# A change to a kernel

A Trainium2 kernel in raw Bass. Each change is traced through the code before it is run; then its result is given, and at the end why.

## The inputs

From the reference program:

~~~python
kernel_name = 'mk_recurrent_d1_jaxref_r8_8e566e'
~~~

The reference program's inputs, by name, type and shape:

~~~text
L0_attn_inputs: float32 [8, 512, 128]
L0_attn_W_qkv: float32 [128, 4096]
L0_attn_W_out: float32 [2048, 128]
L0_ffn_gate_w: float32 [128, 8]
L0_ffn_gate_b: float32 [8]
L0_ffn_w1: float32 [8, 128, 512]
L0_ffn_b1: float32 [8, 512]
L0_ffn_w2: float32 [8, 512, 128]
L0_ffn_b2: float32 [8, 128]
~~~

## The kernel

This version passes the check below. Parts that the changes do not touch are left out, as marked.

~~~python
from contextlib import ExitStack
import numpy as np
import concourse.bass as bass
from concourse import mybir
F32 = mybir.dt.float32
F16 = mybir.dt.float16
U32 = mybir.dt.uint32
BF16 = mybir.dt.bfloat16
ALU = mybir.AluOpType
ACT = mybir.ActivationFunctionType
AX_X = mybir.AxisListType.X
P = 128
NB, SEQ, D = 8, 512, 128
TOK = NB * SEQ
NT = TOK // P
QT = SEQ // P
E, FF = 8, 512
FC = FF // P
HQ, HKV, DH = 32, 16, 64
WS = 64.0
# ... lines 21 to 27 left out
SLOTS = 2
GB = SLOTS * NG
BODIES = NB * HKV // SLOTS
HALF = BODIES // 2
BLK = 256
BT = BLK // P
NBLK = (2 * TOK + E * (BLK - 1)) // BLK
LOAD, STEP, PARTS = 2, 4, 2
WORD = 8
# ... lines 37 to 40 left out
UNROLL = 2
# ... lines 42 to 115 left out
def build(nc, x, w_qkv, w_out, gate_w, gate_b, w1, b1, w2, b2, out):
    slopes = [float(s) for s in alibi_slopes()]
    ctx = ExitStack()
    with ctx:
# ... lines 120 to 123 left out
        X = sb("X", [P, NT, D], F32)
# ... lines 125 to 142 left out
        wo_hi = sb("wo_hi", [P, HKV, D], F16)
        wo_lo = sb("wo_lo", [P, HKV, D], F16)
        mix = sb("mix", [P, NT, D], F32)
        att = sb("att", [P, NT, D], F32)
        b2_row = sb("b2_row", [P, E, D], F16)
# ... lines 148 to 159 left out
        top = sb("top", [P, 8, NT], F32)
        tri32 = sb("tri32", [P, P], F32)
        tri = sb("tri", [P, P], F16)
        chosen = sb("chosen", [P, NT + 1, E], F16)
        ecmp = sb("ecmp", [P, E, E], F32)
        per_e = sb("per_e", [P, 4, E], F32)
        slot_f = sb("slot_f", [P, 2, NT], F32)
        slot_of = sb("slot_of", [P, 2, NT], U32)
        slot_bits = sb("slot_bits", [P, 2, 2, NT], U32)
        blk_f = sb("blk_f", [P, NBLK], F32)
        eights = sb("eights", [1, NBLK // WORD, WORD], F32)
        word_f = sb("word_f", [1, NBLK // WORD], F32)
        blk_word = sb("blk_word", [1, NBLK // WORD], U32)
# ... lines 173 to 185 left out
        scratch, block_no, steps = (route[:, 6 * NT * E + a:6 * NT * E + b].rearrange("p (x y) -> p x y", y=y) for a, b, y in (
# ... lines 187 to 189 left out
        wo_in = wx_hi32[:, E * FC * D - E * D - HKV * D:E * FC * D - E * D]
# ... lines 191 to 194 left out
        SHIFT = ((0, 32), (64, 96))
# ... lines 196 to 198 left out
        V_HI, V_LO = 2, 4 + SLOTS * DH
# ... lines 200 to 203 left out
        rden = sb("rden", [P, SLOTS, 2, QT], F32)
# ... lines 205 to 214 left out
        y_sb = piece(8).rearrange("p (k t d) -> p k t d", k=2, t=BT)
        slot_x = nc.dram_tensor("slot_x", (NBLK * BLK, 2 * D), F16).ap()
        slot_y = nc.dram_tensor("slot_y", (NBLK * BLK, D), F32).ap()
        outs = ctx.enter_context(nc.psum_tensor("outs", [P, 1024], F32))
# ... lines 219 to 225 stand in the diff
            gated0 gated1 gated2 rd0 rd1 nrm0 nrm1 op acc ta0 ta1 ah0 ah1 al0 al1 rows
            turnc crow0 crow1 copied
            qst0 qst1 kst0 kst1 scales
            qmm0 qmm1 qh0 qh1 ql0 ql1 kmm kh kl vmm vh vl
            fin0 fin1 fin2 outd""".split()
        s = {n: sem("s_" + n) for n in names}
        for step in ("scored", "exp", "lo", "valued"):
# ... lines 233 to 241 left out
        def need(eng, name, value):
            if not (isinstance(value, int) and value <= 0):
                eng.wait_ge(s[name], value)
        def group_done(eng, step, n, u):
            need(eng, f"{step}{u % NG}", n * SLOTS + u // NG + 1)
        def slot_scored(eng, n, sl):
            group_done(eng, "scored", n, sl * NG + NG - 1)
        bodies_of_half = [0, HALF]
        def one_window(engine_name, tasks, w, lo, hi, phase, late=(), part=None):
            table = ORDER[lo // HALF][engine_name]
            for name, off, at in table:
                n = w + off
                if name[0] not in tasks or name == "O0" and n in late or (isinstance(w, int) and not lo <= n < hi):
                    continue
                if isinstance(w, int) and n == lo and name in AHEAD[engine_name]:
                    continue
                if part is not None and at * part[1] // 100 != part[0]:
                    continue
# ... lines 260 to 269 stand in the diff
                tasks[name[0]](lo, lo % UNROLL, int(name[1:]))
        def enter_bodies(engine_name, tasks, lo, hi):
            bodies_of_half[:] = lo, hi
            for w in (lo - 2, lo - 1):
                one_window(engine_name, tasks, w, lo, hi, w)
        def run_bodies(eng, engine_name, tasks, lo, hi):
            start, end = lo + (max(TWICE) + UNROLL if lo == 0 else 2 * UNROLL), hi - UNROLL
            for w in range(lo, start):
                one_window(engine_name, tasks, w, lo, hi, w)
            with eng.Fori(start // UNROLL, end // UNROLL) as i_:
                for c in range(UNROLL):
                    one_window(engine_name, tasks, i_ * UNROLL + c, lo, hi, c)
            for w in range(end, hi):
                one_window(engine_name, tasks, w, lo, hi, w)
        def leave_bodies(engine_name, tasks, lo, hi, late=()):
# ... lines 285 to 288 left out
        def begin_half(engine_name, tasks, lo, hi, b):
# ... lines 290 to 292 left out
            for i, name in enumerate(names):
                if i == b:
                    tasks[name[0]](lo, lo % UNROLL, int(name[1:]))
            b -= len(AHEAD["PE"])
            each = (blocks - len(AHEAD["PE"])) // 2
            if b >= 0:
                one_window(engine_name, tasks, lo - 2 + b // each, lo, hi, lo + b // each, part=(b % each, each))
        def block_done(eng, step, j, c):
            need(eng, step, j * STEP + c + 1)
        def store_done(eng, j, c):
            need(eng, f"ystore{c % 2}", (j * (STEP // 2) + c // 2 + 1) * 16)
        def fill_part(j, c, g):
            return ((j - FILL_FROM) * STEP + c) * PARTS + g
        stage_of = [stage[:, i, :] for i in range(NSTG)]
        SPLITS = [
# ... lines 308 to 316 stand in the diff
        def wx_chunk(w, n):
            return w[:, bass.ds(n, 1), :, :].rearrange("p g a d -> p (g a d)")
        def split_hi(i):
            name, src, hi, _ = SPLITS[i]
            nc.scalar.wait_ge(s[name], 16)
            nc.scalar.activation(hi, src, ACT.Copy, scale=WS).then_inc(s["whi"], 1)
        def split_lo(i):
            _, src, hi, lo = SPLITS[i]
# ... lines 325 to 332 stand in the diff
            return a.unsqueeze(2).to_broadcast([P, NT, E])
        ev = eidx[:, :].unsqueeze(1).to_broadcast([P, NT, E])
        RANK = E * FC
        M_ps, S_ps, O_ps, G_ps = ps[0:2], ps[2:4], ps[4:6], ps[6:8]
        def bank_of(name):
            users_of = G_USERS[bodies_of_half[0] // HALF]
            return next(G_ps[b] for b, users in enumerate(users_of) if name in [user for user, _ in users])
        def bank_free(n, name):
            users = next(users for users in G_USERS[bodies_of_half[0] // HALF] if name in [user for user, _ in users])
            i = [user for user, _ in users].index(name)
            for back in range(1, len(users) + 1):
                user, off = users[i - back]
                body = n + off - users[i][1] - (1 if back > i else 0)
                if isinstance(body, int) and not bodies_of_half[0] <= body < bodies_of_half[1]:
                    continue
                last_reader = {"Q0": "ql0", "Q1": "ql1", "K0": "kl", "V0": "vl", "O0": "acc", "C0": f"crow{SLOTS - 1}"}[user]
                need(nc.tensor, last_reader, body + 1)
                return
        LAST = NT - QT
        PIECES = [(0, LAST // 2), (LAST // 2, LAST), (LAST, NT)]
        def out_chunk(v, c):
            t0, t1 = PIECES[c]
            return v[:, t0:t1, :].rearrange("p t d -> p (t d)")
        def finish(eng, c):
            need(eng, "silu", c + 1)
            eng.wait_ge(s["acc"], BODIES if c == 2 else BODIES - PAIRS)
            eng.wait_ge(s["xend"], 64)
            a, g, xx = (out_chunk(v, c) for v in (att, mix, X))
# ... lines 361 to 367 stand in the diff
            if n < FIRST_SENT:
                return []
            t = n - FIRST_SENT + len([b for b in TWICE if b <= n])
            more = [(t - 1, UNROLL, TWICE.index(n))] if n in TWICE else []
            return more + [(t, n % UNROLL, (n - FIRST_SENT) // UNROLL)]
# ... lines 373 to 377 left out
        def v_bank():
            return bank_of("V0")[:, :].rearrange("p (t c) -> p t c", t=QT)
# ... lines 380 to 395 left out
        def _(sp):
# ... lines 397 to 404 left out
            sp.dma_start(gw[:, 0:E], gate_w).then_inc(s["sm"], 16)
            sp.dma_start(gb[:, :], gate_b.rearrange("(a e) -> a e", a=1).to_broadcast([P, E])).then_inc(s["sm"], 16)
            sp.dma_start(b1_in[:, :], b1.rearrange("e (c p) -> (e c) p", p=P)).then_inc(s["sm"], 16)
            for r in (0, 32):
                sp.dma_start(b2_in[r:r + 1, :], b2.rearrange("(a e) d -> a (e d)", a=1)).then_inc(s["sm"], 16)
            sp.dma_start(wo_in.rearrange("p (j d) -> p j d", d=D),
                         w_out.rearrange("(j p) d -> p j d", p=P)).then_inc(s["wo"], 16)
# ... lines 412 to 414 left out
            def stack_queries(n, _, sl):
# ... lines 416 to 419 left out
                for h in range(2):
                    hi, lo = (q_raw[sl][DH * h:DH * h + DH, part, :] for part in range(2))
                    sp.dma_start(q_st[sl][h][0:DH, :, :], hi.unsqueeze(1).to_broadcast([DH, 2, SEQ]))\
                      .then_inc(s[f"qst{sl}"], 16)
                    sp.dma_start(q_st[sl][h][DH:2 * DH, 0, :], lo).then_inc(s[f"qst{sl}"], 16)
            def stack_keys(n, par, sl):
# ... lines 426 to 430 left out
                hi, to = raw[:, 0, :], k_st[par][sl]
                sp.dma_start(to[DH:2 * DH, 0, :], hi).then_inc(s[f"kst{sl}"], 16)
# ... lines 433 to 450 left out
            sp.wait_ge(s["attz"], 1)
# ... lines 452 to 472 left out
            for at in range(UNROLL):
                sp.wait_ge(s[f"sent{at}"], (HALF - FIRST_SENT) // UNROLL * 32)
            sp.wait_ge(s[f"sent{UNROLL}"], len(TWICE) * 32)
# ... lines 476 to 494 left out
            for c, (t0, t1) in enumerate(PIECES):
                sp.wait_ge(s[f"fin{c}"], 1)
                sp.dma_start(ot[:, t0:t1, :], X[:, t0:t1, :]).then_inc(s["outd"], 16)
            sp.wait_ge(s["outd"], 16 * len(PIECES))
        @block.gpsimd
        def _(pool):
# ... lines 501 to 507 left out
            pool.affine_select(out=kmask[:, :], in_=kmask[:, :], compare_op=ALU.is_ge, fill=-BIG,
                               base=SEQ - P, pattern=[[-1, SEQ]], channel_multiplier=1).then_inc(s["consts"], 1)
# ... lines 510 to 513 left out
            def row(ins):
                nonlocal rows
                rows += 1
                ins.then_inc(s["rows"], 1)
# ... lines 518 to 540 left out
            pool.iota(eidx[:, :], [[1, E]], base=0, channel_multiplier=0,
                      allow_small_or_imprecise_dtypes=True).then_inc(s["consts"], 1)
            pool.memset(b2_row[:, :, :], 0.0).then_inc(s["consts"], 1)
            pool.memset(ones[:, :], 1.0).then_inc(s["consts"], 1)
# ... lines 545 to 551 left out
            for i in range(WORD):
                pool.memset(eights[:, :, i:i + 1], float(E ** i))
            pool.memset(chosen[:, NT, :], 0.0).then_inc(s["consts"], 1)
            pool.iota(steps[:, :, :], [[0, E], [BLK, TOK // BLK]], base=0, channel_multiplier=0,
                      allow_small_or_imprecise_dtypes=True).then_inc(s["consts"], 1)
            pool.iota(ecmp[:, :, :], [[1, E], [-1, E]], base=0, channel_multiplier=0,
                      allow_small_or_imprecise_dtypes=True).then_inc(s["consts"], 1)
            pool.iota(block_no[:, :, :], [[1, NBLK], [0, E]], base=0, channel_multiplier=0,
                      allow_small_or_imprecise_dtypes=True).then_inc(s["consts"], 1)
            pool.memset(tri32[:, :], 1.0).then_inc(s["small"], 1)
            pool.wait_ge(s["small"], 3)
            pool.affine_select(out=tri32[:, :], in_=tri32[:, :], compare_op=ALU.is_ge, fill=0.0,
                               base=-1, pattern=[[1, P]], channel_multiplier=-1).then_inc(s["small"], 1)
# ... lines 565 to 585 stand in the diff
                for t, at, used in sent_with(n, par):
                    if isinstance(t, int) and (t, k) == (0, 0):
                        pool.wait_ge(s["routed"], 1)
                        pool.wait_ge(s["zeros"], 16 * ZERO_DMAS)
                    need(pool, f"sent{at}", used * 32)
                    if k == 0:
                        pool.wait_ge(s["rhi"], t + 1)
                        pool.tensor_tensor(row_now[at][:, D:2 * D], mix[:, bass.ds(t, 1), :].rearrange("p a d -> p (a d)"),
                                           row_now[at][:, 0:D], ALU.subtract).then_inc(s["ready0"], 1)
# ... lines 595 to 615 left out
            def lo_part(n, _, u):
                group_done(pool, "exp", n, u)
                r = u % NG
                pool.tensor_tensor(t_lo[r], t_p[r], upper(t_p[r]), ALU.subtract).then_inc(s[f"lo{u % NG}"], 1)
            def weights_lo(n, _par, _):
                pool.wait_ge(s["w_hi"], n + 1)
                pool.tensor_tensor(wx_chunk(wx_lo, n), wx_raw[:, :, :].rearrange("p a d -> p (a d)"),
                                   wx_chunk(wx_hi, n), ALU.subtract).then_inc(s["w_lo"], 1)
            def add_expert(n, par, _):
                t = n - HALF
                for k in range(2):
                    pool.wait_ge(s[f"weighed{k}"], t + 1)
                m = mix[:, bass.ds(t, 1), :].rearrange("p a d -> p (a d)")
# ... lines 629 to 635 stand in the diff
            fetches = {"L": lo_part, "I": fetch_ready, "D": fetch, "G": add_expert}
            enter_bodies("POOL", fetches, HALF, BODIES)
            run_bodies(pool, "POOL", fetches, HALF, BODIES)
            leave_bodies("POOL", fetches, HALF, BODIES)
            finish(pool, 0)
        @block.tensor
        def _(pe):
# ... lines 643 to 646 left out
            def turn_inputs(q):
                for t in range(q * QT, (q + 1) * QT):
                    if q == 0 or t % 2 == 0:
                        pe.wait_ge(s["xnD"], t + 1 if q == 0 else QT + (t - QT) // 2 + 1)
                    else:
                        pe.wait_ge(s["xnA"], (t - QT) // 2 + 1)
                    mm = pe.transpose(x_bank(q)[:, (t % QT) * P:(t % QT + 1) * P], mix[:, t, :], ident[:, :])
                mm.then_inc(s["xtr"], 1)
            def queries(n, _, sl):
                bank_free(n, f"Q{sl}")
                if isinstance(n, int) and n == 0:
                    pe.wait_ge(s["wlo"], Q_PART + 1)
# ... lines 659 to 662 left out
            def keys(n, _par, _):
                bank_free(n, "K0")
                if isinstance(n, int) and n == 0:
                    pe.wait_ge(s["wlo"], K_PART + 1)
                    pe.wait_ge(s["xlo"], 1)
# ... lines 668 to 671 left out
            def vals(n, _par, _):
                bank_free(n, "V0")
                if isinstance(n, int) and n == 0:
                    pe.wait_ge(s["wlo"], V_PART + 1)
# ... lines 676 to 678 left out
                for t in range(QT):
                    tok = slice(t * P, (t + 1) * P)
                    mm = three(bank_of("V0")[:, tok], x_hi[:, tok], x_lo[:, tok], wv_hi[:, w], wv_lo[:, w])
                mm.then_inc(s["vmm"], 1)
            def rough(n, par, j):
# ... lines 684 to 691 left out
                if isinstance(n, int) and n == 0 and j == 0:
                    pe.wait_ge(s["xlo"], NB)
                for i, c0 in ROUNDS[r]:
                    w = (i + 1) * P
                    for h in range(2):
                        head = slice(DH * h, DH * h + DH)
                        mm = pe.matmul(M_ps[h][:, c0:c0 + w], q_raw[sl][head, 0, i * P:(i + 1) * P],
                                       k_st[par][sl][head, 0, 0:w], start=True, stop=True)
                mm.then_inc(s[f"rough{sl}"], 1)
            def turn_shifts(n, par, _):
# ... lines 702 to 705 left out
                for i in range(QT):
                    mm = pe.matmul(bank_of("C0")[:, i * P:(i + 1) * P], spread[par][:, i, :], ident16[:, :],
                                   start=True, stop=True)
                mm.then_inc(s["turnc"], 1)
# ... lines 710 to 731 left out
            def values(n, par, u):
# ... lines 733 to 740 left out
                lo = slice(V_LO + sl * DH, V_LO + (sl + 1) * DH)
                for h, kt, c0 in GROUPS[r]:
# ... lines 743 to 745 left out
                    for i in range(kt, QT):
                        d = O_ps[h][:, i * (DH + 1):(i + 1) * (DH + 1)]
                        c = slice(c0 + (i - kt) * P, c0 + (i - kt + 1) * P)
# ... lines 749 to 751 left out
                        pe.matmul(d[:, OUT_COL[sl]:OUT_COL[sl] + DH], p_hi, v[:, lo], start=False, stop=False,
                                  skip_group_check=True)
                        mm = pe.matmul(d, t_lo[r][:, c], v[:, with_one], start=False,
                                       stop=(closes and i == QT - 1), skip_group_check=True)
# ... lines 756 to 761 stand in the diff
                    for t in range(QT):
                        tok = slice(t * P, (t + 1) * P)
                        mm = three(bank_of("O0")[:, tok], aT[par][sl][:, tok],
                                   aT[par][sl][:, (QT + t) * P:(QT + t + 1) * P],
                                   wo_hi[:, j, :].rearrange("p a d -> p (a d)"),
                                   wo_lo[:, j, :].rearrange("p a d -> p (a d)"),
                                   start=(sl == 0 and t == 0), stop=(sl == SLOTS - 1), shared_bank=True)
                mm.then_inc(s["op"], 1)
# ... lines 770 to 772 left out
            turn_inputs(0)
            bodies_of_half[:] = 0, HALF
            keys(0, 0, 0)
            queries(0, 0, 0)
            queries(0, 0, 1)
# ... lines 778 to 798 stand in the diff
                rank = ps[4][:, RANK:RANK + (NT + 1) * E]
                pe.matmul(rank, tri[:, :], chosen[:, :, :].rearrange("p t e -> p (t e)"), start=True, stop=False,
                          skip_group_check=True)
                for t in range(NT):
                    mm = pe.matmul(rank[:, (t + 1) * E:].rearrange("p (t e) -> p t e", e=E), ones[:, :],
# ... lines 804 to 811 stand in the diff
            pe.wait_ge(s["w_lo"], HALF)
            def hidden(j, c, e, g):
                if g == 0:
                    need(pe, f"xload{c // LOAD % 2}", (j + c // STEP + 1) * 16)
# ... lines 816 to 818 left out
                for i in range(FC // PARTS):
                    w = bass.ds(e * FC + g * (FC // PARTS) + i, 1)
                    mm = three(S_ps[g][:, i * BLK:(i + 1) * BLK].rearrange("p (k q) -> p k q", k=BT),
                               wx_hi[:, w, 0, :].rearrange("p a d -> p (a d)"),
                               wx_lo[:, w, 0, :].rearrange("p a d -> p (a d)"), x_hi, x_lo)
                mm.then_inc(s[f"hmm{g}"], 1)
            def down(j, c, e, g):
# ... lines 826 to 832 left out
                for f in range(g * (FC // PARTS), (g + 1) * (FC // PARTS)):
                    w = bass.ds(e * FC + f, 1)
                    for t in range(BT):
                        cols = slice(f * BLK + t * P, f * BLK + (t + 1) * P)
                        mm = three(y[:, t * D:(t + 1) * D], h_hi[:, c % 2, cols], h_lo[:, c % 2, cols],
# ... lines 838 to 840 left out
                if g == PARTS - 1:
                    mm.then_inc(s["ymm"], 1)
# ... lines 843 to 846 left out
            def number(b):
                if b % WORD == 0:
                    pe.reg_load(word[b // WORD % 2], blk_word[0:1, b // WORD:b // WORD + 1])
                pe.reg_alu(expert[b % 4], word[b // WORD % 2], 3 * (b % WORD), ALU.logical_shift_right)
                pe.reg_alu(expert[b % 4], expert[b % 4], E - 1, ALU.bitwise_and)
            def step_of(j, c, g):
                b = j * STEP + c
                if b + 1 < NBLK:
                    hidden(j, c + 1, expert_of(b + 1), g)
# ... lines 856 to 861 stand in the diff
                hidden(0, 0, expert_of(0), g)
            for sl in range(SLOTS):
                pe.wait_ge(s[f"al{sl}"], HALF)
# ... lines 865 to 886 left out
            for g in range(PARTS):
                pe.wait_ge(s[f"gelu{g}"], NBLK)
            pe.wait_ge(s["yout"], NBLK)
# ... lines 890 to 892 left out
        def _(act):
            def roots(k, t0, t1):
                act.wait_ge(s["var"], k + 1)
                act.activation(rs[:, 1, t0:t1], rs[:, 0, t0:t1], ACT.Sqrt).then_inc(s["rstd"], 1)
            def turned_hi(q):
                act.wait_ge(s["xtr"], q + 1)
                act.copy(xT_hi[:, q * SEQ:(q + 1) * SEQ], x_bank(q)).then_inc(s["xhi"], 1)
            def norm_odd(q):
                for t in range(q * QT + 1, (q + 1) * QT, 2):
                    act.activation(mix[:, t, :], X[:, t, :], ACT.Identity, bias=rs[:, 4, t:t + 1],
                                   scale=rs[:, 2, t:t + 1]).then_inc(s["xnA"], 1)
            def q_hi(n, _, sl):
# ... lines 905 to 907 left out
                act.activation(q_raw[sl][:, 0, :], bank_of(f"Q{sl}")[:, :], ACT.Copy,
                               scale=qscale[:, kv_head(n, sl)]).then_inc(s[f"qh{sl}"], 1)
# ... lines 910 to 915 left out
            def v_hi_part(n, par, _):
                act.wait_ge(s["vmm"], n + 1)
                group_done(act, "valued", n - 2, GB - 1)
                act.activation(v_sp[par][:, :, V_HI:V_HI + SLOTS * DH], v_bank(),
                               ACT.Copy, scale=1.0 / WS).then_inc(s["vh"], 1)
            def gates(c):
                g = out_chunk(mix, c)
                act.activation(g, g, ACT.Silu).then_inc(s["silu"], 1)
            def out_hi(n, _, sl):
                final = isinstance(n, int) and (n, sl) == (BODIES - 1, 1)
                if final:
                    act.wait_ge(s["added"], NT)
# ... lines 928 to 931 left out
                if isinstance(n, int) and (n, sl) == (HALF, 0):
                    for k in range(2):
                        act.wait_ge(s[f"ystore{k}"], NBLK // 2 * 16)
# ... lines 935 to 937 left out
            def shifts(n, _, sl):
                act.wait_ge(s["turnc"], n + 1)
                group_done(act, "scored", n - 1, sl * NG + NG - 1)
                for h in range(2):
                    ins = act.copy(q_st[sl][h][DH:DH + 1, 1, :], bank_of("C0")[SHIFT[sl][h]:SHIFT[sl][h] + 1, :])
                ins.then_inc(s[f"crow{sl}"], 1)
            def exponentials(n, _, u):
# ... lines 945 to 949 left out
                for h, c0, c1 in parts:
                    e = act.activation(t_p[r][:, c0:c1], S_ps[u % 2][:, c0:c1], ACT.Exp,
                                       scale=slope[:, bass.ds(pair_index(n) * 2 * SLOTS + sl * 2 + h, 1)])
                e.then_inc(s[f"exp{r}"], 1)
            def weigh(n, par, k):
# ... lines 955 to 958 left out
                act.activation(to, y, ACT.Copy, scale=top[:, 6 + k, bass.ds(t, 1)]).then_inc(s[f"weighed{k}"], 1)
            def weights_hi(n, _par, _):
# ... lines 961 to 963 left out
                act.activation(raw, raw, ACT.Copy, scale=WS).then_inc(s["w_hi"], 1)
            def send_hi(n, par, _):
# ... lines 966 to 974 left out
            split_hi(Q_PART)
            bodies_of_half[:] = 0, HALF
            act.wait_ge(s["wlo"], V_PART + 1)
# ... lines 978 to 982 left out
            roots(1, QT, NT)
            act.preload_act_table(ACT.Exp)
            act.wait_ge(s["norm"], 1)
            norm_odd(1)
            for q in range(1, NB):
# ... lines 988 to 1006 stand in the diff
            def number(b):
                if b % WORD == 0:
                    act.reg_load(word[b // WORD % 2], blk_word[0:1, b // WORD:b // WORD + 1])
                act.reg_alu(expert[b % 2], word[b // WORD % 2], 3 * (b % WORD), ALU.logical_shift_right)
                act.reg_alu(expert[b % 2], expert[b % 2], E - 1, ALU.bitwise_and)
            def gelus(j, c, g):
# ... lines 1013 to 1015 left out
                for i in range(FC // PARTS):
                    f = g * (FC // PARTS) + i
                    ins = act.activation(h32[:, c % 2, f * BLK:(f + 1) * BLK], S_ps[g][:, i * BLK:(i + 1) * BLK],
                                         ACT.Gelu, bias=b1T[:, bass.ds(e * FC + f, 1)], scale=1.0 / WS)
                ins.then_inc(s[f"gelu{g}"], 1)
                if g == 0 and j * STEP + c + 1 < NBLK:
                    number(j * STEP + c + 1)
            def outputs(j, c):
                block_done(act, "ymm", j, c)
# ... lines 1025 to 1030 stand in the diff
                    gelus(0, c, g)
                if c == 1:
                    act.wait_ge(s["ta0"], HALF * 16)
                if c > 0:
# ... lines 1035 to 1054 left out
        def _(dve):
            nvec = 0
            def small(ins):
                nonlocal nvec
                nvec += 1
                ins.then_inc(s["stat"], 1)
                dve.wait_ge(s["stat"], nvec)
            for h in range(HQ):
                rows = slice(64 * (h % 2), 64 * (h % 2) + 64)
                dve.memset(qscale[rows, h // 2:h // 2 + 1], DH ** -0.5 / WS / slopes[h]).then_inc(s["scales"], 1)
            def statistics(t0, t1):
                nonlocal nvec
                for t in range(t0, t1):
                    dve.wait_ge(s[f"x{t // 8}"], 16)
                    dve.bn_stats(stats[:, t, :], X[:, t, :]).then_inc(s["stat"], 1)
                    nvec += 1
            def scales_of(k, t0, t1):
                dve.wait_ge(s["stat"], nvec)
                for t in range(t0, t1):
                    ins = dve.bn_aggr(mv[:, t, :], stats[:, t, :])
                small(ins)
                r = [rs[:, i, t0:t1] for i in range(5)]
                dve.tensor_scalar(r[0], mv[:, t0:t1, 1], EPS, None, ALU.add).then_inc(s["var"], 1)
                dve.wait_ge(s["rstd"], k + 1)
                small(dve.reciprocal(r[2], r[1]))
                small(dve.tensor_tensor(r[3], r[2], r[2], ALU.mult))
                small(dve.tensor_tensor(r[3], r[3], r[0], ALU.mult))
                small(dve.tensor_scalar(r[3], r[3], -0.5, 1.5, ALU.mult, ALU.add))
                small(dve.tensor_tensor(r[2], r[2], r[3], ALU.mult))
                if k == 1:
                    dve.scalar_tensor_tensor(out=r[4], in0=mv[:, t0:t1, 0], scalar=-1.0, in1=r[2], op0=ALU.mult,
                                             op1=ALU.mult).then_inc(s["norm"], 1)
            def norm_tiles(tiles):
                for t in tiles:
                    dve.tensor_scalar(mix[:, t, :], X[:, t, :], mv[:, t, 0:1], rs[:, 2, t:t + 1],
                                      ALU.subtract, ALU.mult).then_inc(s["xnD"], 1)
            def turned_lo(q):
# ... lines 1092 to 1103 stand in the diff
                    dve.wait_ge(s["gate"], 1)
# ... lines 1105 to 1158 stand in the diff
                                            ALU.logical_shift_left))
# ... lines 1160 to 1165 stand in the diff
                dve.nop(nofuse=True)
                if j < 2:
                    need(dve, "turnc", n - UNROLL + 1)
                    dve.nop(nofuse=True)
                for i, c0 in ROUNDS[r]:
                    w = (i + 1) * P
                    ins = dve.tensor_tensor_reduce(
                        junk[h][:, c0:c0 + w], M_ps[h][:, c0:c0 + w], kmask[:, SEQ - w:SEQ], -1.0 / 1024, 3e38,
                        ALU.add, ALU.min, spread[par][:, i, SHIFT[sl][h]:SHIFT[sl][h] + 1])
                ins.then_inc(s[f"peak{sl}{h}"], 1)
            def q_lo(n, _, sl):
                dve.wait_ge(s[f"qh{sl}"], n + 1)
                dve.scalar_tensor_tensor(
                    out=q_raw[sl][:, 1, :], in0=bank_of(f"Q{sl}")[:, :], scalar=qscale[:, kv_head(n, sl)],
                    in1=q_raw[sl][:, 0, :], op0=ALU.mult, op1=ALU.subtract).then_inc(s[f"ql{sl}"], 1)
# ... lines 1181 to 1185 left out
            def v_lo_part(n, par, _):
                dve.wait_ge(s["vh"], n + 1)
                dve.scalar_tensor_tensor(
                    out=v_sp[par][:, :, V_LO:VW], in0=v_bank(),
                    scalar=1.0 / WS, in1=v_sp[par][:, :, V_HI:V_HI + SLOTS * DH],
                    op0=ALU.mult, op1=ALU.subtract).then_inc(s["vl"], 1)
            def out_lo(n, _, sl):
                dve.wait_ge(s[f"ah{sl}"], n + 1)
                dve.tensor_tensor(by_head(a16[sl][:, SEQ:2 * SEQ]), values_of(sl), by_head(a16[sl][:, 0:SEQ]),
                                  ALU.subtract).then_inc(s[f"al{sl}"], 1)
            def normalise(n, _, sl):
                group_done(dve, "valued", n, sl * NG + NG - 1)
                dve.reciprocal(rden[:, sl, :, :], sums[:, :, :, DEN_COL[sl]]).then_inc(s[f"rd{sl}"], 1)
# ... lines 1199 to 1202 left out
            def accumulate(n, _par, _):
# ... lines 1204 to 1207 left out
                dve.scalar_tensor_tensor(out=a, in0=bank_of("O0")[:, :], scalar=1.0 / WS, in1=a, op0=ALU.mult,
                                         op1=ALU.add).then_inc(s["acc"], 1)
# ... lines 1210 to 1222 left out
            statistics(2 * QT, 4 * QT)
            q_lo(0, 0, 0)
            statistics(4 * QT, NT)
            q_lo(0, 0, 1)
            scales_of(1, QT, NT)
            v_lo_part(0, 0, 0)
            norm_tiles(range(QT, 2 * QT, 2))
            for q in range(1, NB):
                if q + 1 < NB:
                    norm_tiles(range((q + 1) * QT, (q + 2) * QT, 2))
                if q == 2:
                    dve.wait_ge(s["sm"], 80)
                    small(dve.tensor_scalar(gw[:, E:2 * E], gw[:, 0:E], WS, None, ALU.mult))
                    small(dve.tensor_copy(gw16[:, 0, :], gw[:, E:2 * E]))
# ... lines 1237 to 1246 stand in the diff
            def parts(j, c, g):
                cols = slice(g * HID // PARTS, (g + 1) * HID // PARTS)
                block_done(dve, f"gelu{g}", j, c)
                block_done(dve, "ymm", j, c - 2)
                dve.tensor_copy(h_hi[:, c % 2, cols], h32[:, c % 2, cols]).then_inc(s["hhi"], 1)
                dve.wait_ge(s["hhi"], (j * STEP + c) * PARTS + g + 1)
                dve.tensor_tensor(h_lo[:, c % 2, cols], h32[:, c % 2, cols], h_hi[:, c % 2, cols], ALU.subtract)                   .then_inc(s[f"hlo{g}"], 1)
# ... lines 1254 to 1289 left out
~~~

## The check

Each version is built for the chip and then run in the instruction-level simulator with its race detector on. The run must end, and the outputs must be finite and agree with the reference within bounds. A version can fail by a data race, a semaphore race, a deadlock, NaN or inf, wrong values, a read of memory that it has not written, or a refusal by the build. The simulator fills memory that was never written with NaN and refuses most reads of bytes that still belong to an earlier tile.

## Change 1, to the kernel above

~~~diff
--- before.py
+++ after.py
@@ -219,7 +219,7 @@
         ps = [ctx.enter_context(nc.psum_tensor(f"ps{i}", [P, 512], F32))[:, :] if i not in (4, 5)
               else outs[:, (i - 4) * 512:(i - 3) * 512] for i in range(8)]
         names = """x0 x1 x2 x3 wq0 wq1 wo sm ident consts small
-            stat rstd norm xnD xnA xtr xhi xlo b1tr b1 gate gate_w whi wlo attz var topexp gap silu
+            stat rstd norm xnD xnA xtr xhi xlo b1tr b1 gate gate_w whi wlo wo_hi wo_lo numbered attz var topexp gap silu
             picked ranked kept routed zeros ready0 ready1 rhi sent0 sent1 sent2 got00 got01 got10 got11 weighed0 weighed1 added
             w_in w_hi w_lo xend
             xload0 xload1 hmm0 hmm1 gelu0 gelu1 hhi hlo0 hlo1 ymm yout ystore0 ystore1
@@ -260,10 +260,12 @@
                 tasks[name[0]](n, (phase + off) % UNROLL, int(name[1:]))
                 if "Y" in tasks and isinstance(n, int) and (name, n) in FIRST_ONES[engine_name]:
                     tasks["Y"](FIRST_ONES[engine_name].index((name, n)))
-        FIRST_ONES = {"DVE": [("B1", 0), ("B3", 0), ("B5", 0), ("B3", 1), ("B5", 1), ("N0", 0), ("B3", 2), ("B5", 2),
-                              ("N0", 1), ("B3", 3), ("B5", 3)],
-                      "PE": [("V0", 1)], "ACT": [("E4", 0)]}
-        CHOICES = 3
+        FIRST_ONES = {"DVE": [("B1", 0), ("B3", 0), ("B5", 0), ("B7", 0), ("B9", 0), ("B11", 0),
+                              ("B3", 1), ("B5", 1), ("B7", 1), ("B9", 1), ("N0", 0), ("B11", 1),
+                              ("N0", 4), ("N0", 6), ("N0", 8)],
+                      "PE": [("C0", 0)], "ACT": [("C1", 0)],
+                      "POOL": [("L1", 0), ("L3", 0), ("L5", 0), ("L7", 0), ("L9", 0), ("L1", 1), ("L4", 1), ("L6", 1), ("L9", 1)]}
+        CHOICES = 6
         def go_ahead(engine_name, tasks, lo, hi):
             bodies_of_half[:] = lo, hi
             for name in AHEAD[engine_name]:
@@ -308,9 +310,9 @@
             ("wq1", stage_of[1][:, 0:HKV * DH], wk_hi[:, :], wk_lo[:, :]),
             ("wq1", stage_of[1][:, HKV * DH:CH], wv_hi[:, :], wv_lo[:, :]),
             ("wq0", stage_of[0], wq_hi[:, :], wq_lo[:, :]),
-            ("wo", wo_in, wo_hi[:, :, :].rearrange("p j d -> p (j d)"), wo_lo[:, :, :].rearrange("p j d -> p (j d)")),
         ]
-        K_PART, V_PART, Q_PART, O_PART = range(len(SPLITS))
+        K_PART, V_PART, Q_PART = range(len(SPLITS))
+        O_STEPS = 4
         ZERO = NBLK * BLK // P * 2 * D
         ZERO_ROW = NT * 2 * D
         ZERO_DMAS = -(-ZERO // ZERO_ROW)
@@ -325,8 +327,6 @@
             nc.vector.wait_ge(s["whi"], i + 1)
             nc.vector.scalar_tensor_tensor(out=lo, in0=src, scalar=WS, in1=hi, op0=ALU.mult, op1=ALU.subtract)\
                 .then_inc(s["wlo"], 1)
-        def weights_split(eng):
-            eng.wait_ge(s["wlo"], len(SPLITS))
         L, t1, one1, L2, one2, cw = (lg[:, i, :, :] for i in range(6))
         rank_of, total_of = L, t1[:, 0, :]
         def over_e(a):
@@ -361,7 +361,7 @@
             eng.tensor_tensor(a, a, g, ALU.mult).then_inc(s[f"gated{c}"], 1)
             eng.wait_ge(s[f"gated{c}"], 1)
             eng.tensor_tensor(xx, xx, a, ALU.add).then_inc(s[f"fin{c}"], 1)
-        FIRST_SENT, TWICE = 4, (7, 10, 13, 16)
+        FIRST_SENT, TWICE = 2, (5, 8)
         def sent_with(n, par):
             if not isinstance(n, int):
                 return [(n, par, (n - FIRST_SENT) // UNROLL)]
@@ -565,21 +565,32 @@
             pool.wait_ge(s["small"], 4)
             pool.tensor_copy(tri[:, :], tri32[:, :]).then_inc(s["consts"], 1)
             pool.memset(att[:, :, :], 0.0).then_inc(s["attz"], 1)
-            pool.wait_ge(s["sm"], 80)
-            pool.wait_ge(s["consts"], 9)
             b2v = b2_in[:, :].rearrange("p (e d) -> p e d", d=D)
-            done = 4
-            def in_turn(ins):
-                nonlocal done
-                done += 1
+            def in_between(k):
+                if k < O_STEPS:
+                    c = slice(k * HKV * D // O_STEPS, (k + 1) * HKV * D // O_STEPS)
+                    hi, lo = (w[:, :, :].rearrange("p j d -> p (j d)")[:, c] for w in (wo_hi, wo_lo))
+                    pool.wait_ge(s["wo_hi"], 1)
+                    pool.tensor_tensor(lo, wo_in[:, c], hi, ALU.subtract).then_inc(s["wo_lo"], 1)
+                    return
+                k -= O_STEPS
+                if k == 0:
+                    pool.wait_ge(s["sm"], 80)
+                    pool.wait_ge(s["consts"], 9)
+                row = 32 * (k % 4 // 2)
+                v = b2v[row:row + 1]
+                pool.wait_ge(s["small"], 4 + k)
+                name, body = FIRST_ONES["POOL"][k + O_STEPS]
+                group_done(pool, "lo", body, int(name[1:]))
+                if k == 4:
+                    lo = b2_row[32:33, :, :]
+                    ins = pool.tensor_tensor(lo, b2v[32:33], lo, ALU.subtract)
+                elif k % 2 == 0:
+                    ins = pool.tensor_scalar(v, v, WS, 1.0, ALU.mult, ALU.mult)
+                else:
+                    ins = pool.tensor_copy(b2_row[row:row + 1, :, :], v)
                 ins.then_inc(s["small"], 1)
-                pool.wait_ge(s["small"], done)
-            for row in (0, 32):
-                v = b2v[row:row + 1]
-                in_turn(pool.tensor_scalar(v, v, WS, 1.0, ALU.mult, ALU.mult))
-                in_turn(pool.tensor_copy(b2_row[row:row + 1, :, :], v))
-            lo = b2_row[32:33, :, :]
-            in_turn(pool.tensor_tensor(lo, b2v[32:33], lo, ALU.subtract))
+                pool.wait_ge(s["small"], 5 + k)
             def indices(t, k, par):
                 pool.tensor_copy(slot_now[k][par][:, :], slot_of[:, k, bass.ds(t, 1)]).then_inc(s[f"ready{k}"], 1)
             def send_ready(n, par, k):
@@ -629,7 +640,7 @@
                 pool.tensor_tensor(m, m, y_now[1][par][:, :], ALU.add).then_inc(s["added"], 1)
             sends = {"L": lo_part, "I": send_ready, "D": send, "W": weights_lo}
             enter_bodies("POOL", sends, 0, HALF)
-            run_bodies(pool, "POOL", sends, 0, HALF)
+            run_bodies(pool, "POOL", {**sends, "Y": in_between}, 0, HALF)
             leave_bodies("POOL", sends, 0, HALF)
             for k in range(2):
                 pool.wait_ge(s[f"ystore{k}"], NBLK // 2 * 16)
@@ -756,6 +767,8 @@
                 mm.then_inc(s[f"valued{u % NG}"], 1)
             def project(n, par, _):
                 bank_free(n, "O0")
+                if isinstance(n, int) and n == 0:
+                    pe.wait_ge(s["wo_lo"], O_STEPS)
                 for sl in range(SLOTS):
                     need(pe, f"ta{sl}", (n + 1) * 16)
                     j = bass.ds(pair_index(n) * SLOTS + sl, 1)
@@ -778,21 +791,29 @@
             vals(0, 0, 0)
             pe.wait_ge(s["sm"], 80)
             pe.transpose(ps[4][:, 0:E * FC], b1_in[:, :], ident[0:E * FC, 0:E * FC]).then_inc(s["b1tr"], 1)
-            for q in range(1, NB):
-                if q > 4:
-                    pe.wait_ge(s["xlo"], q - 3)
-                turn_inputs(q)
-            pe.wait_ge(s["gate_w"], 1)
-            pe.wait_ge(s["xlo"], NB)
-            for t in range(NT):
+            def gate_products(q):
+                pe.wait_ge(s["xlo"], q + 1)
+                for t in range(q * QT, (q + 1) * QT):
+                    gate_product(t)
+            def gate_product(t):
                 d = ps[5][:, t * E:(t + 1) * E]
                 tok = slice(t * P, (t + 1) * P)
                 pe.matmul(d, xT_hi[:, tok], gw16[:, 0, :], start=True, stop=False)
                 pe.matmul(d, xT_hi[:, tok], gw16[:, 1, :], start=False, stop=False)
                 pe.matmul(d, xT_lo[:, tok], gw16[:, 1, :], start=False, stop=False)
                 mm = pe.matmul(d, xT_lo[:, tok], gw16[:, 0, :], start=False, stop=True)
-            mm.then_inc(s["gate"], 1)
-            enter_bodies("PE", tasks, 0, HALF)
+                if t == NT - 1:
+                    mm.then_inc(s["gate"], 1)
+            for q in range(1, NB):
+                if q > 4:
+                    pe.wait_ge(s["xlo"], q - 3)
+                turn_inputs(q)
+                if q == 4:
+                    pe.wait_ge(s["gate_w"], 1)
+                if q >= 4:
+                    gate_products(q - 4)
+            for q in range(NB - 4, NB):
+                gate_products(q)
             def ranks(_):
                 pe.wait_ge(s["picked"], 1)
                 pe.wait_ge(s["b1"], 1)
@@ -804,8 +825,8 @@
                                    chosen[:, t, :].unsqueeze(1).to_broadcast([P, NT - t, E]),
                                    start=False, stop=(t == NT - 1), skip_group_check=True)
                 mm.then_inc(s["ranked"], 1)
-            weights_split(pe)
-            run_bodies(pe, "PE", {**tasks, "Y": ranks}, 0, HALF)
+            enter_bodies("PE", {**tasks, "Y": ranks}, 0, HALF)
+            run_bodies(pe, "PE", tasks, 0, HALF)
             leave_bodies("PE", tasks, 0, HALF, late=LATE_O)
             for u in range(GB):
                 group_done(pe, "exp", HALF - 1, u)
@@ -856,6 +877,7 @@
                 down(j, c, expert_of(b), g)
                 if g == 0 and b + 2 < NBLK:
                     number(b + 2)
+            pe.wait_ge(s["numbered"], 1)
             for b in range(2):
                 number(b)
             for g in range(PARTS):
@@ -988,19 +1010,20 @@
                 if q + 1 < NB:
                     norm_odd(q + 1)
                 turned_hi(q)
-            split_hi(O_PART)
+            act.wait_ge(s["wo"], 16)
+            act.activation(wo_hi[:, :, :].rearrange("p j d -> p (j d)"), wo_in, ACT.Copy, scale=WS)
+            act.activation(wo_in, wo_in, ACT.Copy, scale=WS).then_inc(s["wo_hi"], 1)
             act.wait_ge(s["b1tr"], 1)
             act.copy(b1T[:, :], ps[4][:, 0:E * FC]).then_inc(s["b1"], 1)
-            enter_bodies("ACT", tasks, 0, HALF)
-            act.wait_ge(s["gap"], 1)
-            act.activation(top[:, 5, :], top[:, 4, :], ACT.Exp).then_inc(s["topexp"], 1)
-            weights_split(act)
-            act.wait_ge(s["consts"], 9)
             def keep_ranks(_):
                 act.wait_ge(s["ranked"], 1)
                 act.copy(rank_of, ps[4][:, RANK:RANK + NT * E].rearrange("p (t e) -> p t e", e=E)).then_inc(s["kept"], 1)
                 act.copy(total_of, ps[4][:, RANK + NT * E:RANK + (NT + 1) * E]).then_inc(s["kept"], 1)
-            run_bodies(act, "ACT", {**tasks, "W": weights_hi, "R": send_hi, "Y": keep_ranks}, 0, HALF)
+            enter_bodies("ACT", {**tasks, "Y": keep_ranks}, 0, HALF)
+            act.wait_ge(s["gap"], 1)
+            act.activation(top[:, 5, :], top[:, 4, :], ACT.Exp).then_inc(s["topexp"], 1)
+            act.wait_ge(s["consts"], 9)
+            run_bodies(act, "ACT", {**tasks, "W": weights_hi, "R": send_hi}, 0, HALF)
             leave_bodies("ACT", {**tasks, "W": weights_hi, "R": send_hi}, 0, HALF)
             word = [act.alloc_register(f"act_word{k}") for k in range(2)]
             expert = [act.alloc_register(f"act_expert{k}") for k in range(2)]
@@ -1025,6 +1048,7 @@
                 store_done(act, j, c - 2)
                 act.copy(y_sb[:, c % 2, :, :].rearrange("p t d -> p (t d)"), O_ps[c % 2][:, 0:BT * D])                   .then_inc(s["yout"], 1)
             act.preload_act_table(ACT.Gelu)
+            act.wait_ge(s["numbered"], 1)
             number(0)
             for c in range(STEP):
                 for g in range(PARTS):
@@ -1092,12 +1116,12 @@
                 dve.wait_ge(s["xhi"], q + 1)
                 cols = slice(q * SEQ, (q + 1) * SEQ)
                 dve.tensor_tensor(xT_lo[:, cols], x_bank(q), xT_hi[:, cols], ALU.subtract).then_inc(s["xlo"], 1)
-            def pick(src, val, idx, hot):
+            def of_value(src, val):
                 small(dve.tensor_reduce(val, src, AX_X, ALU.max))
                 small(dve.tensor_tensor(t1, src, over_e(val), ALU.is_lt))
+            def of_index(idx):
                 small(dve.scalar_tensor_tensor(out=t1, in0=t1, scalar=float(E), in1=ev, op0=ALU.mult, op1=ALU.add))
                 small(dve.tensor_reduce(idx, t1, AX_X, ALU.min))
-                small(dve.tensor_tensor(hot, ev, over_e(idx), ALU.is_equal))
             def choose(k):
                 if k == 0:
                     dve.wait_ge(s["consts"], 9)
@@ -1105,54 +1129,50 @@
                     small(dve.scalar_tensor_tensor(out=L, in0=ps[5][:, 0:NT * E].rearrange("p (t e) -> p t e", e=E),
                                                    scalar=1.0 / WS, in1=gb[:, :].unsqueeze(1).to_broadcast([P, NT, E]),
                                                    op0=ALU.mult, op1=ALU.add))
-                    pick(L, top[:, 0, :], top[:, 1, :], one1)
+                    small(dve.tensor_reduce(top[:, 0, :], L, AX_X, ALU.max))
                 elif k == 1:
+                    small(dve.tensor_tensor(t1, L, over_e(top[:, 0, :]), ALU.is_lt))
+                    of_index(top[:, 1, :])
+                elif k == 2:
+                    small(dve.tensor_tensor(one1, ev, over_e(top[:, 1, :]), ALU.is_equal))
                     small(dve.scalar_tensor_tensor(out=L2, in0=one1, scalar=-3e38, in1=L, op0=ALU.mult, op1=ALU.add))
-                    pick(L2, top[:, 2, :], top[:, 3, :], one2)
+                elif k == 3:
+                    of_value(L2, top[:, 2, :])
+                elif k == 4:
+                    of_index(top[:, 3, :])
                 else:
+                    small(dve.tensor_tensor(one2, ev, over_e(top[:, 3, :]), ALU.is_equal))
+                    dve.tensor_tensor(chosen[:, 0:NT, :], one1, one2, ALU.add).then_inc(s["picked"], 1)
                     dve.tensor_tensor(top[:, 4, :], top[:, 2, :], top[:, 0, :], ALU.subtract).then_inc(s["gap"], 1)
-                    dve.tensor_tensor(chosen[:, 0:NT, :], one1, one2, ALU.add).then_inc(s["picked"], 1)
             blocks, first, end, first_slot = (per_e[:, i, :] for i in range(4))
             over = scratch[:, 0:TOK // BLK * E].rearrange("p (e j) -> p e j", e=E)
             before = scratch[:, 0:E * E].rearrange("p (e f) -> p e f", e=E)
             ended = scratch[:, :].rearrange("p (b e) -> p b e", e=E)
             def route(k):
                 if k == 0:
-                    dve.wait_ge(s["topexp"], 1)
-                    small(dve.tensor_scalar(top[:, 6, :], top[:, 5, :], WS, WS, ALU.mult, ALU.add))
-                    small(dve.reciprocal(top[:, 6, :], top[:, 6, :]))
-                    small(dve.tensor_tensor(top[:, 7, :], top[:, 6, :], top[:, 5, :], ALU.mult))
-                elif k == 1:
                     dve.wait_ge(s["kept"], 2)
                     small(dve.tensor_scalar(ecmp[:, :, :], ecmp[:, :, :], 0.0, None, ALU.is_gt))
                     small(dve.tensor_tensor(over, total_of.unsqueeze(2).to_broadcast([P, E, TOK // BLK]), steps[:, :, :],
                                             ALU.is_gt))
                     small(dve.tensor_reduce(blocks, over, AX_X, ALU.add))
-                elif k == 2:
+                elif k == 1:
                     small(dve.tensor_tensor(before, blocks.unsqueeze(1).to_broadcast([P, E, E]), ecmp[:, :, :], ALU.mult))
                     small(dve.tensor_reduce(first, before, AX_X, ALU.add))
                     small(dve.tensor_tensor(end, first, blocks, ALU.add))
                     small(dve.tensor_scalar(first_slot, first, float(BLK), None, ALU.mult))
-                elif k == 3:
-                    small(dve.tensor_tensor(ended, block_no[:, :, :], end.unsqueeze(1).to_broadcast([P, NBLK, E]), ALU.is_ge))
-                    small(dve.tensor_reduce(blk_f[:, :], ended, AX_X, ALU.add))
-                    small(dve.tensor_scalar(blk_f[:, :], blk_f[:, :], E - 1.0, None, ALU.min))
-                elif k == 4:
-                    small(dve.tensor_tensor(eights[:, :, :], eights[:, :, :],
-                                            blk_f[0:1, :].rearrange("p (a b) -> p a b", b=WORD), ALU.mult))
-                    small(dve.tensor_reduce(word_f[:, :], eights[:, :, :], AX_X, ALU.add))
-                    small(dve.tensor_copy(blk_word[:, :], word_f[:, :]))
+                elif k == 2:
                     small(dve.tensor_tensor(cw, rank_of,
                                             first_slot.unsqueeze(1).to_broadcast([P, NT, E]), ALU.add))
-                elif k == 5:
-                    for k, one in enumerate((one1, one2)):
-                        small(dve.tensor_tensor(t1, cw, one, ALU.mult))
-                        small(dve.tensor_reduce(slot_f[:, k, :], t1, AX_X, ALU.add))
-                elif k == 6:
+                    small(dve.tensor_tensor(t1, cw, one1, ALU.mult))
+                    small(dve.tensor_reduce(slot_f[:, 0, :], t1, AX_X, ALU.add))
+                elif k == 3:
+                    small(dve.tensor_tensor(t1, cw, one2, ALU.mult))
+                    small(dve.tensor_reduce(slot_f[:, 1, :], t1, AX_X, ALU.add))
                     small(dve.tensor_copy(slot_of[:, :, :], slot_f[:, :, :]))
+                elif k == 4:
                     small(dve.tensor_scalar(slot_bits[:, 0, :, :], slot_of[:, :, :], 7, LOAD * BT - 1, ALU.logical_shift_right,
                                             ALU.bitwise_and))
-                else:
+                elif k == 5:
                     small(dve.tensor_scalar(slot_bits[:, 1, :, :], slot_of[:, :, :], P - 1, 2, ALU.bitwise_and,
                                             ALU.logical_shift_left))
                     small(dve.tensor_scalar(slot_of[:, :, :], slot_of[:, :, :], 9, 9, ALU.logical_shift_right,
@@ -1160,6 +1180,20 @@
                     small(dve.tensor_tensor(slot_of[:, :, :], slot_of[:, :, :], slot_bits[:, 0, :, :], ALU.bitwise_or))
                     dve.tensor_tensor(slot_of[:, :, :], slot_of[:, :, :], slot_bits[:, 1, :, :], ALU.bitwise_or)\
                        .then_inc(s["routed"], 1)
+                elif k == 6:
+                    dve.wait_ge(s["topexp"], 1)
+                    small(dve.tensor_scalar(top[:, 6, :], top[:, 5, :], WS, WS, ALU.mult, ALU.add))
+                    small(dve.reciprocal(top[:, 6, :], top[:, 6, :]))
+                    small(dve.tensor_tensor(top[:, 7, :], top[:, 6, :], top[:, 5, :], ALU.mult))
+                elif k == 7:
+                    small(dve.tensor_tensor(ended, block_no[:, :, :], end.unsqueeze(1).to_broadcast([P, NBLK, E]), ALU.is_ge))
+                    small(dve.tensor_reduce(blk_f[:, :], ended, AX_X, ALU.add))
+                    small(dve.tensor_scalar(blk_f[:, :], blk_f[:, :], E - 1.0, None, ALU.min))
+                else:
+                    small(dve.tensor_tensor(eights[:, :, :], eights[:, :, :],
+                                            blk_f[0:1, :].rearrange("p (a b) -> p a b", b=WORD), ALU.mult))
+                    small(dve.tensor_reduce(word_f[:, :], eights[:, :, :], AX_X, ALU.add))
+                    dve.tensor_copy(blk_word[:, :], word_f[:, :]).then_inc(s["numbered"], 1)
             def peaks(n, par, j):
                 sl, r, h = round_of(j)
                 dve.wait_ge(s[f"rough{sl}"], n * NR + r + 1)
@@ -1237,10 +1271,8 @@
                     dve.tensor_tensor(gw16[:, 1, :], gw[:, E:2 * E], gw16[:, 0, :], ALU.subtract)\
                        .then_inc(s["gate_w"], 1)
                 turned_lo(q)
-            split_lo(O_PART)
             dve.wait_ge(s["attz"], 1)
             enter_bodies("DVE", {**tasks, "Y": choose}, 0, HALF)
-            weights_split(dve)
             dve.wait_ge(s["zeros"], 16 * ZERO_DMAS)
             run_bodies(dve, "DVE", {**tasks, "Y": lambda k: route(k - CHOICES)}, 0, HALF)
             leave_bodies("DVE", tasks, 0, HALF, late=LATE_O)
~~~

### Trace

1. Hunks in order.
- Semaphores `wo_hi`, `wo_lo`, `numbered` are added.
- `FIRST_ONES` is retimed: DVE 15 entries, PE `C0`, ACT `C1`, POOL 9 entries. `CHOICES` becomes 6.
- `SPLITS` loses the `wo` part; `O_STEPS = 4`; `weights_split` is removed.
- `FIRST_SENT, TWICE = 2, (5, 8)`.
- Pool: the b2 work and four slices of `wo_lo` move into `in_between`, run at chosen `L` tasks.
- PE: `project` waits `wo_lo`. Gate products (`ps[5]`) interleave with `turn_inputs`. `ranks` (`ps[4]`) moves into `enter_bodies`. A wait on `numbered` is added.
- ACT: `wo_hi` is made and `wo_in` is scaled in place. `keep_ranks` moves to `enter_bodies`. A wait on `numbered` is added.
- DVE: `choose` has six pieces and `route` nine; `blk_word` increments `numbered`; `split_lo(O_PART)` is gone.

2. Sizes: `BODIES = 64`, `HALF = 32`, `RANK = 32`. The rank columns of `ps[4]` run from 32 to 296, inside one bank. No buffer grows.

3. Do the sends still cover 32 tiles? n=2 gives t=0, n=3 t=1, n=4 t=2. n=5 gives t=4 plus extra t=3. n=6 gives 5 and n=7 gives 6. n=8 gives t=8 plus extra t=7, and n=31 gives t=31. In the loop t is taken as `n`, which needs `FIRST_SENT == len(TWICE)`: 2 == 2. Buffers 0 and 1 are each used 15 times; the final wait is `(32 - 2) // 2 * 32 = 480`, which is 15 × 32. The third buffer has `2 * 32`. All counts match.

4. Loop bounds: `start = 8 + 2 = 10`, `end = 30`, so the Fori runs 5 to 15. One-time DVE work ends at `("N0", 8)`. Entries fire only for integer n, so N0 of body 8 must lie in a window below 10, which holds for offsets 0 and -1. `ORDER` is left out, so exact placement of each entry cannot be proved.

5. DVE pieces. Indices 0..5 are `choose`, 6..14 are `route(0..8)`. `choose(0)` makes L and the max; (1) makes t1 and the index; (2) one1 and L2; (3) the second value; (4) its index; (5) one2, `chosen`, gap. Every intermediate goes through `small`, which waits on `stat`. In `route`, `slot_of` is first written in piece 3, `slot_bits[0]` in 4, `routed` in 5. Numbering reads `end` from piece 1 and `block_no` in piece 7. Piece 7 reuses `scratch` after its previous users were waited for. The order among `N0` of body 0 and `B11` of body 1 sits in the omitted table.

6. Could `total_of`, which is `t1[:, 0, :]`, be clobbered? ACT writes it after `ranked`, which follows `picked`, which follows the last choice read of t1. `route(0)` waits `kept` 2 and reads it; t1 is first rewritten in `route(2)`, after the waited read. L is overwritten by `rank_of` after its last read in `choose(2)`. Ordered.

7. Does the earlier rank step make a cycle? PE issues C0 of body 0, which turns the `spread` written by peaks. Then `pe.wait_ge(s["picked"], 1)`. DVE performs `choose(5)` directly behind B11 of body 0, needing only gate and constants, and PE issued all gate products before entering. ACT waits `ranked` behind C1, then `gap`, issued beside `picked`. `topexp` is needed only at `route(6)`. No edge goes back.

8. Gate interleave. At q=4 PE issues `turn_inputs(4)` and then waits `gate_w`; DVE raises that at its q=2, which needs nothing beyond turns already issued. q=7 runs `gate_products(3)` with `xlo` 4; the tail waits 5 to 8. `xlo` follows `xhi`, so both halves of xT exist. Each tile's first matmul has `start=True` in `ps[5]`. The Trainium skill's PSUM page says this clears the bank's bits but not its data; earlier tiles' groups are closed, so their sums stay. Could a transpose share `ps[5]`? `x_bank` is left out; its reuse distance of four (`q - 3` for q > 4) fits four banks, and no printed line places one on `ps[5]`.

9. The `wo` split. ACT waits `wo` 16, writes `wo_hi`, then scales `wo_in` in place and increments `wo_hi`. Is the first write covered by the second's increment? The Trainium skill describes ScalarE as a strict FIFO, so the later increment covers the earlier write. Pool waits 1 and subtracts fp16 `wo_hi` from fp32 SBUF `wo_in`, both legal for GpSimd. Slices are 512 columns, four times, covering 2048. PE `project(0)` waits `wo_lo` 4. It also needs the `ta` copies of body 0, hence all of body 0's values, so L1, L3, L5 and L7 of body 0 come first. No deadlock.

10. `wo_in` aliases `wx_hi32[1024:3072]`. A chunk of `wx_hi` is 128 words, so `weights_hi(8)` is the first to overwrite it, and chunk 24 is the first over words 3072 and up, where `b2_in` would fit. The removed `weights_split(act)` used to guard the former. What orders it now? Pool's four reads precede PE's wait in `project(0)`. Later PE scores and values feed ACT's exponentials of bodies 3 to 7, before body 8's chunk. The b2 steps finish at L9 of body 1, and later `lo` increments reach ACT through `values`. The race closes transitively.

11. Pool counts: `small` is 4 after `affine_select`; in_between steps 0..4 wait 4..8, increment, and wait 5..9, so the final 9 is as before. Rows are 0,0,32,32 and then the subtraction. `group_done(pool, "lo", ...)` waits an increment already issued by that L task. `sm` 80 and `consts` 9 are reached independently.

12. The first values write of `ps[4]` against `keep_ranks`: ACT now copies the ranks at C1 of body 0, earlier than E4, so any wait on `kept` is met sooner. The wait lines of `values` are left out.

13. `blk_word`: written at `route(8)`, with `numbered` incremented on that instruction. PE and ACT both wait 1 before `number`, the printed `reg_load` readers. `top[:, 6:8]` is written in body 4 and read in the second half.

14. Weighing: the riskiest new access is the late Pool read of `wo_in` against ACT's chunk 8, closed by `pe.wait_ge(s["wo_lo"], O_STEPS)` and the scoring chain behind it. Remaining doubt is the omitted `ORDER` table and what shares memory with the `route` tile, now read until body 6. No printed line shows a fault, so the forecast is that it passes.

Verdict before the run: it passes the check (chance of passing: 75 in 100).

### Result

The version passed the check. It also gave the right result on a Trainium2 chip.

## Why change 1 passed

A near version failed with a data race:

~~~text
RaceCondition: Serialization hazard (Pool instruction with Q7 core 2 reading SBUF partitions 32-47 then Pool instruction with Q7 core 0 reading SBUF partitions 32-47): the earlier instruction is Pool instruction #177 and engine Pool is only synchronized with Pool instructions through #166 when the current instruction issues; two Q7 cores both reading, or both writing, the same 16 SBUF partitions at the same time can corrupt data and hang the Pool engine (seen on trn2 hardware). Make the Pool engine wait for the earlier instruction's completion before it issues the current one.
Earlier instruction:
[cut]
~~~

From that version to this one:

~~~diff
--- before.py
+++ after.py
@@ -265,5 +265,5 @@
                               ("N0", 4), ("N0", 6), ("N0", 8)],
                       "PE": [("C0", 0)], "ACT": [("C1", 0)],
-                      "POOL": [("L1", 0), ("L4", 0), ("L7", 0), ("L1", 1), ("L4", 3), ("L4", 4), ("L4", 5), ("L4", 6), ("L4", 7)]}
+                      "POOL": [("L1", 0), ("L3", 0), ("L5", 0), ("L7", 0), ("L9", 0), ("L1", 1), ("L4", 1), ("L6", 1), ("L9", 1)]}
         CHOICES = 6
         def go_ahead(engine_name, tasks, lo, hi):
@@ -581,4 +581,6 @@
                 v = b2v[row:row + 1]
                 pool.wait_ge(s["small"], 4 + k)
+                name, body = FIRST_ONES["POOL"][k + O_STEPS]
+                group_done(pool, "lo", body, int(name[1:]))
                 if k == 4:
                     lo = b2_row[32:33, :, :]
@@ -589,4 +591,5 @@
                     ins = pool.tensor_copy(b2_row[row:row + 1, :, :], v)
                 ins.then_inc(s["small"], 1)
+                pool.wait_ge(s["small"], 5 + k)
             def indices(t, k, par):
                 pool.tensor_copy(slot_now[k][par][:, :], slot_of[:, k, bass.ds(t, 1)]).then_inc(s[f"ready{k}"], 1)
~~~

The easiest place to break is the b2 work now slipped between `lo_part` tasks. `lo_part` most likely spans all partitions from 0, so Q7 core 2 reads 32-47. The steps k = 2, 3, 4 read `b2v[32:33]` or `b2_row[32:33, :, :]`. Cores are counted from the operand's start partition, so core 0 reads 32-47 there. Program order does not hold one core behind another; the Trainium skill's GPSIMD page says consecutive Pool instructions are no barrier.

`group_done(pool, "lo", body, int(name[1:]))` closes the forward pair: it waits for the `L` task just issued. Each core works in order, so that completion covers older Pool work too. `pool.wait_ge(s["small"], 5 + k)` closes the reverse pair, b2 step then next Pool task.

The near version lacked both lines and kept only `pool.wait_ge(s["small"], 4 + k)`, which covers the previous b2 step. Its message says core 2 reading 32-47, then core 0 reading 32-47, with Pool synchronised only through #166 while the earlier instruction is #177. The pair is likely an `L` subtraction and the k = 2 `tensor_scalar`. The deciding rule comes from the message; the retimed table supplies no wait. The near version on a chip: not run.

The trace in hindsight. The forecast was right, but the trace never named the Q7 core hazard. Step 11 came nearest: it recounted `small` (waits 4 to 8, then 5 to 9) and saw that `group_done` waits on the `L` just issued, without saying what either wait prevents.

Step 14 is false: "the riskiest new access is the late Pool read of `wo_in`". The near version's run shows a race between Pool reads of partitions 32-47, with start partitions 0 and 32.

Steps 4, 5, 8 and 12 rested on left-out lines (`ORDER`, `x_bank`, the waits in `values`), and step 10 guessed where `b2_in` lies. The pass settles these for this version in the simulator; the chip run shows only a right result.

To carry over. When Pool instructions whose operands start at another partition, such as 32, are moved between full-height Pool instructions, map each operand's cores from its start partition. Check for a completion wait both before and after the moved instruction.
